# Reordered token row layout and split expert token loads in the mixture-of-experts stage

A Trainium2 kernel in raw Bass, reviewed for correctness before it was run.

## The reference

~~~python
import numpy as np
import jax
import jax.numpy as jnp
def _softmax(x, axis=-1):
    return jax.nn.softmax(x, axis=axis)
def _gelu(x):
    return jax.nn.gelu(x, approximate=True)
def _silu(x):
    return jax.nn.silu(x)
def _sigmoid(x):
    return jax.nn.sigmoid(x)
def _layernorm(x, axis=-1, eps=1e-05):
    m = jnp.mean(x, axis=axis, keepdims=True)
    v = jnp.var(x, axis=axis, keepdims=True)
    return (x - m) / jnp.sqrt(v + eps)
def _scatter_add(tgt, idx, src, axis=0):
    return tgt.at[idx].add(src)
def _segment_sum(src, seg, n):
    return jax.ops.segment_sum(src, seg, n)
kernel_name = 'mk_gps_d1_gnn_r16_ed1417'
def setup_inputs(seed: int=0):
    np.random.seed(seed)
    _w = jnp.asarray
    def _rec_inputs():
        import jax
        import jax.numpy as jnp
        _gk = jax.random.key(seed)
        x = -0.0003713 + 1 * jax.random.normal(jax.random.fold_in(_gk, 1), (3125, 256), jnp.float32)
        _s = jax.random.randint(jax.random.fold_in(_gk, 2), (25000,), 0, 3125, jnp.int32)
        _d = jax.random.randint(jax.random.fold_in(_gk, 3), (25000,), 0, 3125, jnp.int32)
        _loop = jnp.arange(3125, dtype=jnp.int32)
        src = jnp.concatenate([_s, _d, _loop])
        dst = jnp.concatenate([_d, _s, _loop])
        _o = jnp.argsort(dst, stable=True)
        src = src[_o]
        dst = dst[_o]
        edge_weight = jax.random.uniform(jax.random.fold_in(_gk, 12), (53125,), jnp.float32, 0.0, 0.999999)
        return (x, src, dst, edge_weight)
    x, src, dst, edge_weight = _rec_inputs()
    def _L0_gnn_setup():
        import jax, jax.numpy as jnp
        import numpy as np
        N = 3125
        E = 50000
        D = 256
        HD = 128
        LAYERS = 2
        HEADS = 4
        def _spmm(row, col, val, x):
            return jax.ops.segment_sum(val[:, None] * x[col], row, num_segments=N)
        key = jax.random.key(seed)
        ks = jax.random.split(key, 6)
        inputs_emb = jax.random.normal(ks[0], (N, D), dtype=jnp.float32)
        edge_row = jax.random.randint(ks[1], (E,), 0, N, dtype=jnp.int32)
        edge_col = jax.random.randint(ks[2], (E,), 0, N, dtype=jnp.int32)
        edge_val = jax.random.uniform(ks[3], (E,), dtype=jnp.float32)
        W0 = jax.random.normal(ks[4], (HD, D), dtype=jnp.float32) * (1.0 / np.sqrt(D))
        b0 = jnp.zeros((HD,), dtype=jnp.float32)
        W1 = jax.random.normal(ks[5], (HD, HD), dtype=jnp.float32) * (1.0 / np.sqrt(HD))
        b1 = jnp.zeros((HD,), dtype=jnp.float32)
        return {'inputs_emb': inputs_emb, 'W0': W0, 'b0': b0, 'W1': W1, 'b1': b1, 'edge_val': edge_val, 'edge_row': edge_row, 'edge_col': edge_col}
    _L0_gnn_all = _L0_gnn_setup()
    _L0_gnn_in = {k: v for k, v in _L0_gnn_all.items() if k in ('W0', 'b0', 'W1', 'b1')}
    del _L0_gnn_all
    def _L0_mix_setup():
        import jax, jax.numpy as jnp
        import numpy as np
        import math
        EMBED = 256
        HEADS = 4
        HEAD_DIM = EMBED // HEADS
        OUT_DIM = 256
        LN_EPS = 1e-05
        def _qkv_init(key):
            spread = math.sqrt(3.0 / EMBED)
            gain, delta = (0.01, 0.01)
            w = jax.random.uniform(key, (EMBED, EMBED), minval=-spread, maxval=spread) * gain
            return w + delta * jnp.eye(EMBED, dtype=w.dtype)
        def _layer_norm(x, g, b):
            mu = jnp.mean(x, axis=-1, keepdims=True)
            var = jnp.mean(jnp.square(x - mu), axis=-1, keepdims=True)
            return (x - mu) * jax.lax.rsqrt(var + LN_EPS) * g + b
        def _split_heads(x, B, S):
            return x.reshape(B, S, HEADS, HEAD_DIM).transpose(0, 2, 1, 3)
        key = jax.random.key(seed)
        ks = jax.random.split(key, 6)
        seq = jax.random.normal(ks[0], (4, 512, EMBED), dtype=jnp.float32)
        wq = _qkv_init(ks[1])
        wk = _qkv_init(ks[2])
        wv = _qkv_init(ks[3])
        bound = 1.0 / math.sqrt(EMBED)
        wo = jax.random.uniform(ks[4], (OUT_DIM, EMBED), minval=-bound, maxval=bound)
        bo = jax.random.uniform(ks[5], (OUT_DIM,), minval=-bound, maxval=bound)
        ln_k_g = jnp.ones((HEAD_DIM,), jnp.float32)
        ln_k_b = jnp.zeros((HEAD_DIM,), jnp.float32)
        ln_v_g = jnp.ones((HEAD_DIM,), jnp.float32)
        ln_v_b = jnp.zeros((HEAD_DIM,), jnp.float32)
        return {'seq': seq, 'wq': wq, 'wk': wk, 'wv': wv, 'wo': wo, 'bo': bo, 'ln_k_g': ln_k_g, 'ln_k_b': ln_k_b, 'ln_v_g': ln_v_g, 'ln_v_b': ln_v_b}
    _L0_mix_all = _L0_mix_setup()
    _L0_mix_in = {k: v for k, v in _L0_mix_all.items() if k in ('wq', 'wk', 'wv', 'wo', 'bo', 'ln_k_g', 'ln_k_b', 'ln_v_g', 'ln_v_b')}
    del _L0_mix_all
    def _L0_ffn_setup():
        import math
        import jax, jax.numpy as jnp
        import numpy as np
        CAPACITY_FACTOR = 1.25
        key = jax.random.key(seed)
        ks = jax.random.split(key, 5)
        B, L, D, F, E = (8, 512, 256, 1024, 8)
        h = jax.random.normal(ks[0], (B, L, D), dtype=jnp.float32)
        gate_w = jax.random.normal(ks[1], (D, E), dtype=jnp.float32) * 0.02
        gate_b = jnp.zeros((E,), dtype=jnp.float32)
        w1 = jax.random.normal(ks[2], (E, D, F), dtype=jnp.float32) * (1.0 / math.sqrt(D))
        b1 = jnp.zeros((E, F), dtype=jnp.float32)
        w2 = jax.random.normal(ks[3], (E, F, D), dtype=jnp.float32) * (1.0 / math.sqrt(F))
        b2 = jnp.zeros((E, D), dtype=jnp.float32)
        return {'h': h, 'gate_w': gate_w, 'gate_b': gate_b, 'w1': w1, 'b1': b1, 'w2': w2, 'b2': b2}
    _L0_ffn_all = _L0_ffn_setup()
    _L0_ffn_in = {k: v for k, v in _L0_ffn_all.items() if k in ('gate_w', 'gate_b', 'w1', 'b1', 'w2', 'b2')}
    del _L0_ffn_all
    return {'x': x, 'src': src, 'dst': dst, 'edge_weight': edge_weight, 'L0_gnn_W0': _L0_gnn_in['W0'], 'L0_gnn_b0': _L0_gnn_in['b0'], 'L0_gnn_W1': _L0_gnn_in['W1'], 'L0_gnn_b1': _L0_gnn_in['b1'], 'L0_mix_wq': _L0_mix_in['wq'], 'L0_mix_wk': _L0_mix_in['wk'], 'L0_mix_wv': _L0_mix_in['wv'], 'L0_mix_wo': _L0_mix_in['wo'], 'L0_mix_bo': _L0_mix_in['bo'], 'L0_mix_ln_k_g': _L0_mix_in['ln_k_g'], 'L0_mix_ln_k_b': _L0_mix_in['ln_k_b'], 'L0_mix_ln_v_g': _L0_mix_in['ln_v_g'], 'L0_mix_ln_v_b': _L0_mix_in['ln_v_b'], 'L0_ffn_gate_w': _L0_ffn_in['gate_w'], 'L0_ffn_gate_b': _L0_ffn_in['gate_b'], 'L0_ffn_w1': _L0_ffn_in['w1'], 'L0_ffn_b1': _L0_ffn_in['b1'], 'L0_ffn_w2': _L0_ffn_in['w2'], 'L0_ffn_b2': _L0_ffn_in['b2']}
def reference(x, src, dst, edge_weight, L0_gnn_W0, L0_gnn_b0, L0_gnn_W1, L0_gnn_b1, L0_mix_wq, L0_mix_wk, L0_mix_wv, L0_mix_wo, L0_mix_bo, L0_mix_ln_k_g, L0_mix_ln_k_b, L0_mix_ln_v_g, L0_mix_ln_v_b, L0_ffn_gate_w, L0_ffn_gate_b, L0_ffn_w1, L0_ffn_b1, L0_ffn_w2, L0_ffn_b2):
    import jax
    import jax.numpy as jnp
    def _L0_gnn_ref(inputs_emb, W0, b0, W1, b1, edge_val, edge_row, edge_col):
        import jax, jax.numpy as jnp
        import numpy as np
        N = 3125
        E = 50000
        D = 256
        HD = 128
        LAYERS = 2
        HEADS = 4
        def _spmm(row, col, val, x):
            return jax.ops.segment_sum(val[:, None] * x[col], row, num_segments=N)
        weights = [(W0, b0), (W1, b1)]
        h = _spmm(edge_row, edge_col, edge_val, inputs_emb)
        head_outs = []
        for _ in range(HEADS):
            outputs = h
            layer_outs = []
            for l, (W, b) in enumerate(weights):
                z = _spmm(edge_row, edge_col, edge_val, outputs)
                AxW = jax.nn.softmax(z @ W.T + b, axis=1)
                outputs = AxW if l == 0 else jnp.concatenate([AxW, AxW], axis=1)
                layer_outs.append(AxW)
            head_outs.append(jnp.concatenate(layer_outs, axis=1) + h)
        final = jnp.mean(jnp.stack(head_outs), axis=0)
        return jnp.tanh(final)
    def _L0_mix_ref(seq, wq, wk, wv, wo, bo, ln_k_g, ln_k_b, ln_v_g, ln_v_b):
        import jax, jax.numpy as jnp
        import numpy as np
        import math
        EMBED = 256
        HEADS = 4
        HEAD_DIM = EMBED // HEADS
        OUT_DIM = 256
        LN_EPS = 1e-05
        def _qkv_init(key):
            spread = math.sqrt(3.0 / EMBED)
            gain, delta = (0.01, 0.01)
            w = jax.random.uniform(key, (EMBED, EMBED), minval=-spread, maxval=spread) * gain
            return w + delta * jnp.eye(EMBED, dtype=w.dtype)
        def _layer_norm(x, g, b):
            mu = jnp.mean(x, axis=-1, keepdims=True)
            var = jnp.mean(jnp.square(x - mu), axis=-1, keepdims=True)
            return (x - mu) * jax.lax.rsqrt(var + LN_EPS) * g + b
        def _split_heads(x, B, S):
            return x.reshape(B, S, HEADS, HEAD_DIM).transpose(0, 2, 1, 3)
        B, S, _ = seq.shape
        q = _split_heads(seq @ wq.T, B, S)
        k = _split_heads(seq @ wk.T, B, S)
        v = _split_heads(seq @ wv.T, B, S)
        k = _layer_norm(k, ln_k_g, ln_k_b)
        v = _layer_norm(v, ln_v_g, ln_v_b)
        kv = jnp.einsum('bhsd,bhse->bhde', k, v) / S
        ga = jnp.einsum('bhsd,bhde->bhse', q, kv)
        ga = ga.transpose(0, 2, 1, 3).reshape(B, S, EMBED)
        return ga @ wo.T + bo
    def _L0_ffn_ref(h, gate_w, gate_b, w1, b1, w2, b2):
        import math
        import jax, jax.numpy as jnp
        import numpy as np
        CAPACITY_FACTOR = 1.25
        B, L, D = h.shape
        E = gate_w.shape[1]
        T = B * L
        C = max(1, math.ceil(CAPACITY_FACTOR * T / E))
        x = h.reshape(T, D)
        logits = x @ gate_w + gate_b
        probs = jax.nn.softmax(logits, axis=-1)
        idx = jnp.argmax(probs, axis=-1)
        prb = jnp.take_along_axis(probs, idx[:, None], axis=1)[:, 0]
        one_hot = jax.nn.one_hot(idx, E, dtype=jnp.float32)
        pos = (jnp.cumsum(one_hot, axis=0) * one_hot).sum(-1).astype(jnp.int32) - 1
        kept = pos < C
        pos_safe = jnp.where(kept, pos, C)
        buf = jnp.zeros((E, C, D), dtype=h.dtype).at[idx, pos_safe].set(x, mode='drop')
        hmid = jax.nn.relu(jnp.einsum('ecd,edf->ecf', buf, w1) + b1[:, None, :])
        ybuf = jnp.einsum('ecf,efd->ecd', hmid, w2) + b2[:, None, :]
        pos_g = jnp.minimum(pos, C - 1)
        y_tok = ybuf[idx, pos_g] * (prb * kept)[:, None]
        y = y_tok.reshape(B, L, D)
        y = jnp.nan_to_num(y, nan=0.0, posinf=10000.0, neginf=-10000.0)
        return y
    xn = _layernorm(x, axis=-1)
    x = x + _L0_gnn_ref(xn, L0_gnn_W0, L0_gnn_b0, L0_gnn_W1, L0_gnn_b1, edge_weight, src, dst) + _L0_mix_ref(xn[None], L0_mix_wq, L0_mix_wk, L0_mix_wv, L0_mix_wo, L0_mix_bo, L0_mix_ln_k_g, L0_mix_ln_k_b, L0_mix_ln_v_g, L0_mix_ln_v_b)[0]
    x = x + _L0_ffn_ref(_layernorm(x, axis=-1)[None], L0_ffn_gate_w, L0_ffn_gate_b, L0_ffn_w1, L0_ffn_b1, L0_ffn_w2, L0_ffn_b2)[0]
    return x
_drawn_inputs = setup_inputs
def setup_inputs(seed=0):
    import zlib
    import numpy as np
    out = dict(_drawn_inputs(seed))
    spreads = {'L0_gnn_b0': (0.0, 2.0),
     'L0_gnn_b1': (0.0, 2.0),
     'L0_mix_ln_k_g': (1.0, 0.6),
     'L0_mix_ln_k_b': (0.0, 0.8),
     'L0_mix_ln_v_g': (1.0, 0.6),
     'L0_mix_ln_v_b': (0.0, 0.8),
     'L0_ffn_gate_b': (0.0, 0.1),
     'L0_ffn_b1': (0.0, 0.8),
     'L0_ffn_b2': (0.0, 0.606)}
    factors = {'L0_gnn_W0': 15.929,
     'L0_gnn_W1': 64.0,
     'L0_mix_wq': 8.0,
     'L0_mix_wk': 8.0,
     'L0_mix_wv': 7.797,
     'L0_mix_wo': 7.79,
     'L0_mix_bo': 3.949}
    for name, (base, spread) in spreads.items():
        noise = np.random.default_rng([zlib.crc32(name.encode()), seed]).standard_normal(out[name].shape)
        drawn = base * np.exp(spread * noise) if base else spread * noise
        out[name] = jnp.asarray(drawn.astype(out[name].dtype))
    for name, factor in factors.items():
        out[name] = (out[name] * factor).astype(out[name].dtype)
    return out
~~~

## The kernel before

This version passed the check below.

Parts that the change does not touch are left out, as marked.

~~~python
from contextlib import ExitStack, contextmanager
import concourse.bass as bass
from concourse import mybir
from concourse.alu_op_type import AluOpType as ALU
F32 = mybir.dt.float32
BF16 = mybir.dt.bfloat16
F16 = mybir.dt.float16
I32 = mybir.dt.int32
ACT = mybir.ActivationFunctionType
AX_X = mybir.AxisListType.X
ds = bass.ds
N = 3125
E = 53125
D = 256
H = 128
P = 128
NT = 25
NE = 8
CAPX = 489
XS = 512
ROW = 2 * 256 + 2
NOWHERE = 1 << 20
F = 1024
NH = 8
HD = 64
FMAX = 3.4028234663852886e38
LAST = N - (NT - 1) * P
NP = NT * P
NR = NT + 1
EXTRA = NT
NG = NT * NR
EP = 125
ET = E // EP
WC = 18
C2 = WC // 2
WIN = P * WC
SW = NR * WC
GROUPS = ((0, 2), (2, 6), (6, 11), (11, 16), (16, 21), (21, 25))
KT = 5
OWN = 1024.0
MAGIC = float(1.5 * 2 ** 23)
CHUNK = 391
EPS = 1e-5
NWL = 18
NTR = 23
STRIPS = [list(range(4 * k, min(4 * k + 4, NT))) for k in range(7)]
NS = len(STRIPS)
UNITS = [[(j, s) for s in STRIPS[k]] for k in range(NS - 1) for j in range(NT)]
UNITS += [[(j, NT - 1) for j in range(i, min(i + 4, NT))] for i in range(0, NT, 4)]
NU = len(UNITS)
NC = 32
LEAD = NT
def strip_of(u):
    return min(u // NT, NS - 1)
def chunk_of(u):
    return u // 5
def last_unit(n):
    return min(5 * n + 4, NU - 1)
def strip_end(k):
    return NT * (k + 1) - 1 if k < NS - 1 else NU - 1
KV_LAG = 5
HOT_IT, BUILD_IT, APPLY_IT = 2, 3, 4
HN_AT = {}
for _t in range(NT - 1):
    _k, _i = _t // 4, _t % 4
    HN_AT[NT * _k + 30 + (5 * _i if _k < 5 else _i)] = _t
MIX_AT = {40 + 4 * _m: _m for _m in range(NT)}
T1_AT, M_AT = 34, 36
SINGLE = 36
def bank_of(u):
    return 0 if u <= SINGLE else u % 2
def ge(eng, semaphore, value):
    if not isinstance(value, int) or value > 0:
        eng.wait_ge(semaphore, value)
def graph_program(nc, a, out):
    ctx = ExitStack()
    with ctx:
        def sb(name, shape, dt=F32):
            return ctx.enter_context(nc.sbuf_tensor(name, shape, dt))
        def sem(name):
            return ctx.enter_context(nc.semaphore(name))
        def dram(name, shape, dt=F32):
            return nc.dram_tensor(name, shape, dt, kind="Internal").ap()
        adj_dram = dram("adj_dram", [NC, P, 5 * 512])
        xbuf_dram = dram("xbuf_dram", [NE * XS, ROW])
        XX = sb("XX", [P, NT, ROW])
        X1, XN = XX[:, :, 0:D], XX[:, :, D:2 * D]
        kp, ids = XX[:, :, 2 * D], XX[:, :, 2 * D + 1].bitcast(I32)
        XT = sb("XT", [P, 2, NP])
        HB = sb("HB", [P, NT, D])
        RY = sb("RY", [P, 6450])
        RING = sb("RING", [P, 5, 2560])
        W = sb("W", [P, 4096])
        hb = HB[:, :, :].rearrange("p t d -> p (t d)")
        xtf = XT[:, :, :].rearrange("p c n -> p (c n)")
        ring = RING[:, :, :].rearrange("p s n -> p (s n)")
        src_w = hb[:, 0:450].bitcast(I32)
        dst_w = hb[:, 450:900].bitcast(I32)
        val_w = hb[:, 900:1350]
        srcf, dstf, quo, diag, inv = (hb[:, 1350 + 90 * i:1440 + 90 * i] for i in range(5))
        grp = hb[:, 1800:2025].bitcast(BF16)
        pay = hb[:, 2025:3150].bitcast(BF16).rearrange("p (f n) -> p f n", f=5)
        rank = hb[:, 3150:3375].bitcast(F16)
        iota_s = hb[:, 3375:3609].bitcast(BF16)
        fresh = hb[:, 3609:3843].bitcast(BF16)
        iota_sp = hb[:, 3844:3870].bitcast(BF16)
        ohs = [hb[:, 3870 + 234 * i:4104 + 234 * i].bitcast(BF16) for i in range(2)]
        scan = [hb[:, 4338 + 234 * i:4572 + 234 * i].bitcast(BF16) for i in range(2)]
        ohp = [hb[:, 4806 + 234 * i:5040 + 234 * i].bitcast(BF16) for i in range(2)]
        wq_n = hb[:, 5376:5888].rearrange("p (r n) -> p r n", r=2)
        woT = hb[:, 5888:6400].rearrange("p (r n) -> p r n", r=2)
        blank = hb[:, 5376:5376 + ROW]
        recs = RY[:, 0:5 * NG].rearrange("p (f n) -> p f n", f=5)
        S0 = RY[:, 0:NT * H].rearrange("p (t n) -> p t n", n=H)
        Y = RY[:, 3250:6450].rearrange("p (t n) -> p t n", n=H)
        ohk = [RY[:, 3250 + 1152 * i:4402 + 1152 * i].bitcast(BF16) for i in range(2)]
        V = W[:, 0:2340].bitcast(BF16).rearrange("p (b n) -> p b n", b=2)
        khat = [W[:, 2340 + 512 * i:2852 + 512 * i] for i in range(2)]
        sq = W[:, 3364:3876]
        dflat = W[0:EP, 0:425].bitcast(I32)
        cmp = W[0:EP, 425:850]
        samp = W[0:EP, 850:867]
        cnt = W[0:EP, 870:895]
        base_f = W[0:1, 900:925]
        base_i = sb("base_i", [1, NT], I32)
        t1s = W[:, 2340:2852].rearrange("p (c n) -> p c n", c=2)
# ... lines 127 to 139 left out
        KC = [ring[:, 5120 + 512 * i:5632 + 512 * i] for i in range(5)] + [RY[:, 5554:6066]]
# ... lines 141 to 157 left out
        b2_b = ring[:, 6144:6144 + NE * D]
        xbs = ring[:, 8192:8192 + 8 * ROW].rearrange("p (s c f) -> p s c f", s=2, c=4)
        ybs = W[:, 0:2048].rearrange("p (s c f) -> p s c f", s=2, c=4)
        hmT = RY[:, 0:4096].rearrange("p (c f) -> p c f", c=8)
# ... lines 162 to 190 left out
        M = W[:, 3364:3876].rearrange("p (c n) -> p c n", c=2)
# ... lines 192 to 196 left out
        OHS = gate[:, 200:408].rearrange("p (t e) -> p t e", e=NE)
# ... lines 198 to 208 left out
        ps = ctx.enter_context(nc.psum_tensor("ps", [P, 8, 512], F32))
        BUILD = (0, 1)
        ACC = 3
        KVACC = 2
        RANK = 5
        MISC = 6
        PROD = 7
        HNB = 5
        MIXB = 6
        TURN = (2, 7)
        XTB = 3
        LGB = 5
        CNB = 6
# ... lines 222 to 265 left out
        s_xz = sem("s_xz")
        s_turned = sem("s_turned")
        s_xt = sem("s_xt")
        s_prod = sem("s_prod")
        s_sq = sem("s_sq")
        s_hvar = sem("s_hvar")
        s_hroot = sem("s_hroot")
        s_khat = sem("s_khat")
        s_kvt = sem("s_kvt")
        s_kacc = sem("s_kacc")
        s_ksum = sem("s_ksum")
        s_kvp = sem("s_kvp")
        s_t1 = sem("s_t1")
        s_t1v = sem("s_t1v")
        s_m = sem("s_m")
        s_mv = sem("s_mv")
        s_ald = [sem(f"s_ald{i}") for i in range(5)]
        s_zc = sem("s_zc")
        s_zev = [sem(f"s_zev{l}") for l in (0, 1)]
        s_zt = [sem(f"s_zt{l}") for l in (0, 1)]
        s_nm = [sem(f"s_nm{l}") for l in (0, 1)]
        s_ex = [sem(f"s_ex{l}") for l in (0, 1)]
        s_sm = [sem(f"s_sm{l}") for l in (0, 1)]
        s_sum = [sem(f"s_sum{l}") for l in (0, 1)]
        s_tanh = [sem(f"s_tanh{l}") for l in (0, 1)]
        s_xn2 = sem("s_xn2")
        s_gturn = sem("s_gturn")
        s_xtb = sem("s_xtb")
        s_lg = sem("s_lg")
        s_lgr = sem("s_lgr")
        s_tb = sem("s_tb")
        s_exp8 = sem("s_exp8")
        s_one8 = sem("s_one8")
        s_cnt = sem("s_cnt")
        s_cntr = sem("s_cntr")
        s_slot = sem("s_slot")
        s_disp = sem("s_disp")
        s_b2 = sem("s_b2")
        s_wl = [sem(f"s_wl{i}") for i in range(2)]
        s_xbt = sem("s_xbt")
        s_xbv = sem("s_xbv")
        s_hid = sem("s_hid")
        s_hidv = sem("s_hidv")
        s_y = sem("s_y")
        s_yv = sem("s_yv")
        s_pre = sem("s_pre")
        m_load = sem("m_load")
        m_iota = sem("m_iota")
        m_prep = sem("m_prep")
        m_pair = sem("m_pair")
        m_mm = sem("m_mm")
        m_add = sem("m_add")
        m_store = sem("m_store")
        m_kept = sem("m_kept")
        m_chunk = sem("m_chunk")
        m_app = sem("m_app")
        m_hev = sem("m_hev")
        m_hnt = sem("m_hnt")
        m_hrd = sem("m_hrd")
        s_row = sem("s_row")
        s_out = sem("s_out")
        @contextmanager
        def more_rounds(eng):
            count = eng.value_load(rounds[0:1, 0:1], min_val=1, max_val=2)
            with eng.If(count > 1):
                with eng.Fori(1, count) as k:
                    yield k
        block = ctx.enter_context(nc.Block())
        @block.sync
        def _(sp):
            flat = lambda name: a[name].rearrange("(p t) -> p t", t=ET)
            sp.dma_start(dflat, flat("dst")).then_inc(s_dst, 16)
            sp.wait_ge(s_base, 1)
            for g, (t0, t1) in enumerate(GROUPS):
                with sp.Fori(t0, t1) as j:
                    first = sp.value_load(base_i[0:1, ds(j, 1)], min_val=0, max_val=E - WIN)
                    for to, name in ((src_w, "src"), (dst_w, "dst"), (val_w, "edge_weight")):
                        sp.dma_start(to[:, ds(j * WC, WC)], a[name][ds(first, WIN)].rearrange("(p c) -> p c", c=WC)).then_inc(s_win[g], 16)
            sp.wait_ge(s_zero, 3)
            sp.dma_start(xbuf_dram.rearrange("(p c) d -> p c d", p=P), blank.unsqueeze(1).to_broadcast([P, NE * XS // P, ROW])).then_inc(s_xz, 16)
            sp.wait_ge(s_rounds, 1)
            with more_rounds(sp):
                sp.wait_ge(s_mixp, NT)
                sp.wait_ge(s_app, NU)
                sp.wait_ge(s_hnt, NT)
                for i in range(2):
                    sp.wait_ge(s_ast[i], 16 * NC // 2)
                sp.sem_inc(m_kept, 1)
                sp.dma_start(e_dst, flat("dst")).then_inc(m_load, 16)
                sp.dma_start(e_src, flat("src")).then_inc(m_load, 16)
                sp.dma_start(e_val, flat("edge_weight")).then_inc(m_load, 16)
                wide = adj_dram[0:30].rearrange("(k c) p n -> k c p n", c=5)
                def put(c, jj, last):
                    j = c * 5 + jj
                    sp.wait_ge(m_add, j + 2)
                    sp.dma_start(wide[:, ds(c, 1), :, jj * 512:(jj + 1) * 512].rearrange("k a p n -> (a p) k n"),
                                 e_tile[:, 0:6 * 512].rearrange("p (k n) -> p k n", k=6)).then_inc(m_store, 16)
                    to = adj_dram[31, :, jj * P:(jj + 1) * P] if last else adj_dram[30][:, ds(c * 5 * P + jj * P, P)]
                    sp.dma_start(to, e_tile[:, 6 * 512:NP]).then_inc(m_store, 16)
                    sp.wait_ge(m_store, j * 32 + 32)
                    sp.sem_inc(m_kept, 1)
                with sp.Fori(0, 4) as c:
                    for jj in range(5):
                        put(c, jj, False)
                for jj in range(5):
                    put(4, jj, True)
                with sp.Fori(0, 6) as k:
                    for c in range(5):
                        sp.wait_ge(m_app, k * 5 + c + 1)
                        sp.dma_start(e_chunk, adj_dram[ds(k * 5 + c, 1), :, :].rearrange("a p n -> p (a n)")).then_inc(m_chunk, 16)
                sp.wait_ge(m_app, 31)
                sp.dma_start(e_chunk, adj_dram[30]).then_inc(m_chunk, 16)
                sp.wait_ge(m_app, 32)
                sp.dma_start(e_chunk[:, 0:5 * P], adj_dram[31, :, 0:5 * P]).then_inc(m_chunk, 16)
                sp.wait_ge(m_app, 33)
                sp.wait_ge(m_hrd, NT + 1)
            def weights(e, s):
                sp.dma_start(w1s[s], a["L0_ffn_w1"][ds(e, 1), :, :].rearrange("a (c p) f -> p (a c) f", p=P)).then_inc(s_wl[s], 16)
                sp.dma_start(w2s[s], a["L0_ffn_w2"][ds(e, 1), :, :].rearrange("a (c p) f -> p (a c) f", p=P)).then_inc(s_wl[s], 16)
            def tokens(e, s):
                sp.dma_start(xbs[:, s, :, :], xbuf_dram[ds(e * XS, XS), :].rearrange("(c p) f -> p c f", p=P)).then_inc(s_wl[s], 16)
            def before(t0, t1):
                last = min(t1, NT - 1)
                sp.dma_start(out[t0 * P:last * P, :].rearrange("(t p) d -> p t d", p=P), X1[:, t0:last, :]).then_inc(s_pre, 16)
                if t1 == NT:
                    sp.dma_start(out[last * P:N, :], X1[0:LAST, last, :]).then_inc(s_pre, 16)
            for l in (0, 1):
                for q in range(NC):
                    g = l * NC + q
                    if l == 0:
                        sp.wait_ge(s_ast[q % 2], 16 * (q // 2 + 1))
                    if g == 0:
                        sp.wait_ge(s_khat, NT)
                    elif g == 1:
                        sp.wait_ge(s_bmm, NU)
                    elif g == 3:
                        sp.wait_ge(s_app, NU)
                        for i in range(2):
                            sp.wait_ge(s_ast[i], 16 * NC // 2)
                    elif g >= 5:
                        sp.wait_ge(s_zc, g - 4)
                    w = 5 * 512 if q < NC - 1 else 5 * P
                    sp.dma_start(RING[:, slot_of[g % 5], 0:w], adj_dram[q, :, 0:w]).then_inc(s_ald[g % 5], 16)
                    if g == 10:
                        sp.wait_ge(s_mixp, NT)
                        weights(0, 0)
            sp.wait_ge(s_var, NS - 1)
            before(0, 20)
            sp.wait_ge(s_zc, 2 * NC)
            weights(1, 1)
            sp.dma_start(b2_b, a["L0_ffn_b2"].rearrange("e d -> (e d)").partition_broadcast(P)).then_inc(s_b2, 16)
            sp.wait_ge(s_disp, 16 * NT)
            tokens(0, 0)
            tokens(1, 1)
            sp.wait_ge(s_var, NS + 1)
            before(20, NT)
            for e in range(NE - 2):
                sp.wait_ge(s_yv, 4 * (e + 1))
                weights(e + 2, e % 2)
                sp.wait_ge(s_out, 16 * 4 * (e + 1))
                tokens(e + 2, e % 2)
            sp.wait_ge(s_out, 16 * 4 * NE)
        @block.gpsimd
        def _(gp):
            gp.iota(ints[:, 0:NT], pattern=[[P, NT]], base=0, channel_multiplier=0).then_inc(s_const, 1)
            gp.memset(ones_f[:, :], 1.0).then_inc(s_const, 1)
            gp.memset(X1[:, NT - 1, :], 0.0).then_inc(s_zero, 1)
            gp.iota(ids, pattern=[[P, NT]], base=0, channel_multiplier=1).then_inc(s_zero, 1)
            gp.iota(ints[:, 32:32 + P], pattern=[[1, P]], base=0, channel_multiplier=0).then_inc(s_const, 1)
            gp.iota(ints[:, 160:160 + 2 * P], pattern=[[1, P], [0, 2]], base=1 + int(OWN), channel_multiplier=0).then_inc(s_const, 1)
            gp.iota(ints[:, 416:416 + SW], pattern=[[1, NR], [0, WC]], base=0, channel_multiplier=0).then_inc(s_const, 1)
            gp.iota(ints[:, 900:900 + SW], pattern=[[0, NR], [1, WC]], base=0, channel_multiplier=0).then_inc(s_const, 1)
            gp.iota(ints[:, 1400:1400 + 2 * NR], pattern=[[1, NR], [0, 2]], base=0, channel_multiplier=0).then_inc(s_const, 1)
            gp.wait_ge(s_const, 2)
            gp.affine_select(out=before_f, in_=ones_f[:, :], compare_op=ALU.is_gt, fill=0.0,
                             base=0, pattern=[[1, P]], channel_multiplier=-1).then_inc(s_const, 1)
            gp.affine_select(out=ident[:, :], in_=ones_f[:, :], compare_op=ALU.is_equal, fill=0.0,
                             base=0, pattern=[[1, P]], channel_multiplier=-1).then_inc(s_const, 1)
            gp.affine_select(out=upto[:, :], in_=ones_f[:, :], compare_op=ALU.is_ge, fill=0.0,
                             base=0, pattern=[[1, P]], channel_multiplier=-1).then_inc(s_const, 1)
            gp.wait_ge(s_w, 16 * NWL)
            for it in range(NT + 1):
                if it:
                    j = it - 1
                    w1, w2, w3 = (recs[:, f, j * NR:(j + 1) * NR] for f in (2, 3, 4))
                    gp.wait_ge(s_recrd, j + 1)
                    gp.tensor_tensor(w1, w1, w2, ALU.add).then_inc(s_wpart, 1)
                    gp.wait_ge(s_wpart, j + 1)
                    gp.tensor_tensor(w1, w1, w3, ALU.add).then_inc(s_wsum, 1)
                if it < NT:
                    gp.wait_ge(s_xn, it + 1)
                    gp.wait_ge(s_stats, NT)
                    gp.tensor_tensor(X1[:, it, :], X1[:, it, :], bo_b[:, :], ALU.add).then_inc(s_bo, 1)
            gp.wait_ge(s_mv, 1)
            gp.memset(blank, 0.0).then_inc(s_blank, 1)
            gp.wait_ge(s_blank, 1)
            gp.memset(blank[:, 2 * D + 1:ROW].bitcast(I32), NOWHERE).then_inc(s_zero, 1)
            gp.wait_ge(s_rounds, 1)
            with more_rounds(gp):
                gp.wait_ge(s_app, NU)
# ... lines 466 to 469 left out
            for k in range(NS):
                gp.wait_ge(s_slot, k + 1)
                for j in STRIPS[k]:
                    n = P if j < NT - 1 else LAST
                    gp.indirect_dma_start(xbuf_dram[:, :], bass.IndirectOffsetOnAxis(ap=sidx[0:n, j:j + 1], axis=0),
                                          XX[0:n, j, :], None, bounds_check=NE * XS - 1, oob_is_err=False).then_inc(s_disp, 16)
            gp.wait_ge(s_pre, 16 * 3)
            for e in range(NE):
                for c in range(4):
                    n = min(P, CAPX - c * P)
                    gp.wait_ge(s_row, 4 * e + c + 1)
                    gp.indirect_dma_start(out[:, :], bass.IndirectOffsetOnAxis(ap=xbs[0:n, e % 2, c, 2 * D + 1:ROW].bitcast(I32), axis=0),
                                          ybs[0:n, e % 2, c, :], None, bounds_check=N - 1, oob_is_err=False).then_inc(s_out, 16)
        @block.scalar
        def _(act):
            act.wait_ge(s_zero, 1)
            act.dma_start(X1[:, 0:NT - 1, :], a["x"][0:(NT - 1) * P, :].rearrange("(j p) d -> p j d", p=P)).then_inc(s_x, 16)
            act.dma_start(X1[0:LAST, NT - 1, :], a["x"][(NT - 1) * P:N, :]).then_inc(s_x, 16)
            half = lambda name: a[name].rearrange("(r p) n -> p r n", p=P)
            col = lambda name: a[name].rearrange("(p a) -> p a", a=1)
# ... lines 490 to 507 left out
            def normal(j):
                nc.scalar.activation(XN[:, j, :], X1[:, j, :], ACT.Identity, bias=lnb[:, j:j + 1], scale=lnr[:, j:j + 1]).then_inc(s_xn, 1)
            def turned(j):
                act.wait_ge(s_turned, j + 1)
# ... lines 512 to 631 left out
            def rows_out(e, s):
                for c in range(2):
                    act.wait_ge(s_xbt, 2 * e + c + 1)
                    nc.scalar.copy(xbT[:, s, c, :], ps[:, c, :]).then_inc(s_xbv, 1)
            def hidden(e):
# ... lines 637 to 647 left out
        def _(dve):
# ... lines 649 to 792 left out
            def mixed(m):
                dve.wait_ge(s_mixp, m + 1)
                dve.wait_ge(s_bo, m + 1)
                v.tensor_tensor(X1[:, m, :], X1[:, m, :], ps[:, MIXB, 0:D], ALU.add).then_inc(s_mrd, 1)
            def kv_tail():
                dve.wait_ge(s_kvt, NT)
# ... lines 799 to 822 left out
            for j in range(NT):
                v.bn_stats(bst[:, j, :], X1[:, j, :]).then_inc(s_stats, 1)
            dve.wait_ge(s_stats, NT)
            every_tile = slice(0, NT)
# ... lines 827 to 880 left out
            with more_rounds(dve):
# ... lines 882 to 894 left out
                with dve.Fori(0, NT) as j:
                    with dve.Fori(0, ET) as c:
                        dve.wait_ge(m_mm, j * ET + c + 1)
                        v.tensor_scalar(e_dot, iota_n[0:EP, :], e_dstf[:, ds(c, 1)], e_val[:, ds(c, 1)], ALU.is_equal, ALU.mult)
                        v.tensor_scalar(e_row, e_iota[0:EP, :], e_srcf[:, ds(c, 1)], None, ALU.is_equal).then_inc(m_pair, 1)
                    dve.wait_ge(m_mm, j * ET + ET + 1)
                    dve.wait_ge(m_pair, j * ET + ET)
# ... lines 902 to 907 left out
                def strip(k, w, chunks):
                    dve.wait_ge(m_app, chunks)
                    v.tensor_copy(hTs[0][:, :, 0:w * P], ps[:, ACC:ACC + 2, 0:w * P]).then_inc(m_hev, 1)
                    for i in range(w):
                        t = k * 4 + i
                        dve.wait_ge(m_hnt, t + 1)
                        v.tensor_copy(HB[:, ds(t, 1), :].rearrange("p a n -> p (a n)"), ps[:, HNB, 0:D])
                        v.tensor_copy(Y[:, ds(t, 1), :].rearrange("p a n -> p (a n)"), ps[:, HNB, D:D + H]).then_inc(m_hrd, 1)
                with dve.Fori(0, NS - 1) as k:
                    strip(k, 4, k * 5 + 6)
                strip(NS - 1, 1, 33)
                dve.wait_ge(m_hrd, NT + 1)
            for k in range(NS):
# ... lines 921 to 929 left out
                dve.wait_ge(s_tanh[0], k + 1)
                link(v.tensor_tensor(X1[:, t, 0:H], X1[:, t, 0:H], tbuf[b][:, 0:n, :], ALU.add))
            def biased(k):
                b, n = k % 2, len(STRIPS[k])
# ... lines 934 to 944 left out
            def finished(k):
                b, n = k % 2, len(STRIPS[k])
                t = slice(4 * k, 4 * k + n)
                dve.wait_ge(s_tanh[1], k + 1)
                link(v.tensor_tensor(X1[:, t, H:D], X1[:, t, H:D], tbuf[b][:, 0:n, :], ALU.add))
                for j in STRIPS[k]:
                    last = v.bn_stats(bst[:, j, :], X1[:, j, :])
                link(last)
                variance(t)
            def normal(k):
                rstd(slice(4 * k, 4 * k + len(STRIPS[k])), k + 2)
                for j in STRIPS[k]:
                    last = v.tensor_scalar(XN[:, j, :], X1[:, j, :], lnm[:, j:j + 1], lnr[:, j:j + 1], ALU.subtract, ALU.mult)
                last.then_inc(s_xn2, 1)
            def chosen(k):
# ... lines 960 to 978 left out
            def slotted(k):
# ... lines 980 to 993 left out
                link(v.tensor_tensor(pos, pos, keep, ALU.add))
                v.scalar_tensor_tensor(out=sidx[:, t], in0=eid, scalar=float(XS), in1=pos, op0=ALU.mult, op1=ALU.add).then_inc(s_slot, 1)
            link(v.memset(OHS[:, 0, :], 0.0))
            for k in range(1, NS - 1):
                if k >= 2:
                    chosen(k - 2)
                biased(k - 1)
                if k >= 2:
                    slotted(k - 2)
                summed(k - 1)
                finished(k - 1)
                normal(k - 1)
            a5, a6 = NS - 2, NS - 1
            chosen(a5 - 1)
            biased(a5)
            slotted(a5 - 1)
            summed(a5)
            biased(a6)
            finished(a5)
            summed(a6)
            normal(a5)
            finished(a6)
            normal(a6)
            chosen(a5)
            slotted(a5)
            chosen(a6)
            slotted(a6)
            def yblock(e, s):
                for c in range(4):
                    n = min(P, CAPX - c * P)
                    y = ybs[0:n, s, c, :]
                    dve.wait_ge(s_y, 4 * e + c + 1)
                    if e >= 2 and c == 0:
                        dve.wait_ge(s_out, 16 * 4 * (e - 1))
                    v.tensor_tensor(y, ps[0:n, 5 + c % 2, 0:D], b2_b[0:n, e * D:(e + 1) * D], ALU.add).then_inc(s_yv, 1)
                    dve.wait_ge(s_yv, 4 * e + c + 1)
                    link(v.tensor_scalar(y, y, xbs[0:n, s, c, 2 * D:2 * D + 1], None, ALU.mult))
                    v.tensor_scalar(nanm[0:n, 0, :], y, FMAX, None, ALU.is_gt)
                    v.tensor_scalar(nanm[0:n, 1, :], y, -FMAX, None, ALU.is_lt)
                    link(v.tensor_tensor(nanm[0:n, 2, :], y, y, ALU.not_equal))
                    link(v.copy_predicated(y, nanm[0:n, 0, :], big[0:n, :].to_broadcast([n, D])))
                    link(v.copy_predicated(y, nanm[0:n, 1, :], nbig[0:n, :].to_broadcast([n, D])))
                    link(v.copy_predicated(y, nanm[0:n, 2, :], zpad[0:n, :].to_broadcast([n, D])))
                    v.tensor_tensor(y, y, xbs[0:n, s, c, 0:D], ALU.add).then_inc(s_row, 1)
            dve.wait_ge(s_b2, 16)
            for e in range(NE):
                dve.wait_ge(s_wl[e % 2], 48 * (e // 2 + 1))
                yblock(e, e % 2)
        @block.tensor
        def _(pe):
            def flip(dst, src, n=P):
                return nc.tensor.transpose(dst, src, ident[0:n, 0:n])
            pe.wait_ge(s_const, 10)
            pe.wait_ge(s_cnt0, 1)
            nc.tensor.matmul(ps[0:1, 0, 0:NT], ones_f[0:EP, 0:1], cnt, start=True, stop=True).then_inc(s_tot0, 1)
            pe.wait_ge(s_w, 16 * NWL)
            for w, name in enumerate((wk_n, wv_n)):
                for r in range(2):
                    for c in range(2):
                        flip(ps[:, 4 + c, w * D + r * P:w * D + (r + 1) * P], name[:, r, c * P:(c + 1) * P]).then_inc(s_wt, 1)
            for r in range(2):
                for c in range(2):
                    flip(ps[:, 6, c * D + r * P:c * D + (r + 1) * P], wo_n[:, r, c * P:(c + 1) * P]).then_inc(s_wt, 1)
            for c in range(2):
                flip(ps[:, 7, c * P:(c + 1) * P], W0_n[:, c * P:(c + 1) * P]).then_inc(s_wt, 1)
            flip(ps[:, 7, 2 * P:3 * P], W1_n).then_inc(s_wt, 1)
            for f in range(8):
                flip(ps[:, 7, 3 * P + f * NE:3 * P + (f + 1) * NE], b1_n[:, f * P:(f + 1) * P], NE).then_inc(s_wt, 1)
            pe.wait_ge(s_constv, 1)
            pe.wait_ge(s_base, 1)
            def ranks(j):
                b = j % 2
                sc = scan[b].rearrange("p (s c) -> p s c", c=WC)
                pe.wait_ge(s_scan, j + 1)
                ge(pe, s_ranked, j)
                o = ps[:, RANK, 0:SW]
                nc.tensor.matmul(o, before[:, :], sc[:, :, WC - 1:WC].to_broadcast([P, NR, WC]), start=True, stop=False)
                nc.tensor.matmul(o, ident_b[:, :], scan[b], start=False, stop=False)
                nc.tensor.matmul(o, own_b[:, :], ohs[b], start=False, stop=True).then_inc(s_rank, 1)
            def slots(j):
                b = j % 2
                k = ohk[b].rearrange("p (c k i) -> p c k i", k=P, i=2)
                p = V[:, b, :].rearrange("p (f c s i) -> p f c s i", f=5, s=NR, i=2)
                pe.wait_ge(s_pay, j + 1)
                ge(pe, s_recrd, j)
                for c in range(WC):
                    last = nc.tensor.matmul(ps[:, MISC, 0:5 * NR], k[:, c // 2, :, c % 2], p[:, :, c // 2, :, c % 2], start=(c == 0), stop=(c == WC - 1))
                last.then_inc(s_slotted, 1)
            def turn(m):
                pe.wait_ge(s_xn, m + 1)
                ge(pe, s_xt, m)
                ge(pe, s_recrd, m - 1)
                flip(ps[:, MISC, D:D + P], XN[:, m, 0:P])
                flip(ps[:, MISC, D + P:2 * D], XN[:, m, P:2 * P]).then_inc(s_turned, 1)
            def product(m):
                pe.wait_ge(s_xt, m + 1)
# ... lines 1090 to 1118 left out
            def apply(u):
# ... lines 1120 to 1125 left out
                for i, (j, s) in enumerate(UNITS[u]):
                    for dd in range(2):
                        w = XN[:, j, dd * H:(dd + 1) * H]
                        if k < NS - 1:
                            if i == 0:
# ... lines 1131 to 1142 left out
            def nodes(ht, i):
                c0, c1 = (ht[:, c, i * P:(i + 1) * P] for c in range(2))
                flip(ps[:, HNB, 0:P], c0)
                flip(ps[:, HNB, P:2 * P], c1)
                nc.tensor.matmul(ps[:, HNB, D:D + H], c0, W0T[:, 0, :], start=True, stop=False, skip_group_check=True)
                last_of_nodes[0] = nc.tensor.matmul(ps[:, HNB, D:D + H], c1, W0T[:, 1, :], start=False, stop=True, skip_group_check=True)
# ... lines 1149 to 1193 left out
            with more_rounds(pe):
# ... lines 1195 to 1210 left out
                def rows(w, tiles, loaded):
                    pe.wait_ge(m_chunk, loaded)
                    for i, j in enumerate(tiles):
                        for dd in range(2):
                            last = nc.tensor.matmul(ps[:, ACC + dd, 0:w], XN[:, j, dd * H:(dd + 1) * H], e_chunk[:, i * w:(i + 1) * w],
                                                    start=(j == 0), stop=True, skip_group_check=True)
                    last.then_inc(m_app, 1)
# ... lines 1218 to 1258 left out
            def turns(l, k):
# ... lines 1260 to 1265 left out
                for i in range(len(STRIPS[k])):
                    o, z = ps[:, TURN[b], i * P:(i + 1) * P], zts[b][:, i * P:(i + 1) * P]
                    last = flip(o, z) if l == 0 else nc.tensor.matmul(o, z, W1T[:, :], start=True, stop=True)
                last.then_inc(s_zt[l], 1)
            def gate_turn(k):
                pe.wait_ge(s_xn2, k + 1)
                ge(pe, s_xtb, k)
                for i, j in enumerate(STRIPS[k]):
                    for c in range(2):
                        last = flip(ps[:, XTB + i // 2, i % 2 * D + c * P:i % 2 * D + (c + 1) * P], XN[:, j, c * P:(c + 1) * P])
                last.then_inc(s_gturn, 1)
            def logits(k):
                pe.wait_ge(s_xtb, k + 1)
                ge(pe, s_lgr, k)
                for i in range(len(STRIPS[k])):
                    for c in range(2):
                        last = nc.tensor.matmul(ps[:, LGB, i * NE:(i + 1) * NE], xtb[k % 2][:, i, c * P:(c + 1) * P], gate_w[:, c, :], start=(c == 0), stop=(c == 1))
                last.then_inc(s_lg, 1)
            def counts(k):
                n = len(STRIPS[k])
                pe.wait_ge(s_one8, k + 1)
                ge(pe, s_cntr, k)
                o = ps[:, CNB, 0:n * NE]
                nc.tensor.matmul(o, upto[:, :], OH8[:, 4 * k:4 * k + n, :].rearrange("p t e -> p (t e)"), start=True, stop=False)
                nc.tensor.matmul(o, ones_f[:, :], OHS[:, 4 * k:4 * k + n, :].rearrange("p t e -> p (t e)"), start=False, stop=True).then_inc(s_cnt, 1)
            def later(f, *args):
                return lambda: f(*args)
            for k in range(NS):
                strip(0, k, {7: [later(turns, 0, k - 1)]} if k else {})
            turns(0, NS - 1)
            for k in range(NS):
                inserts = {}
                if k >= 2:
                    inserts[2] = [later(logits, k - 2)]
                    inserts[10] = [later(counts, k - 2)]
                if k >= 1:
                    inserts[5] = [later(turns, 1, k - 1)]
                    if k < NS - 1:
                        inserts[23] = [later(gate_turn, k - 1)]
                strip(1, k, inserts)
            turns(1, NS - 1)
            gate_turn(NS - 2)
            logits(NS - 2)
            gate_turn(NS - 1)
            counts(NS - 2)
            logits(NS - 1)
            counts(NS - 1)
            def rows_in(e, s):
                pe.wait_ge(s_wl[s], 48 * (e // 2 + 1))
                ge(pe, s_xbv, 2 * e)
                for c in range(2):
                    for b in range(4):
                        last = flip(ps[:, c, b * P:(b + 1) * P], xbs[:, s, b, D + c * P:D + (c + 1) * P])
                    last.then_inc(s_xbt, 1)
            def up(e, s):
                pe.wait_ge(s_xbv, 2 * e + 2)
                for f in range(8):
                    ge(pe, s_hidv, 8 * e + f - 2)
                    for c in range(2):
                        last = nc.tensor.matmul(ps[:, 2 + f % 3, 0:CAPX], w1s[s][:, c, f * P:(f + 1) * P], xbT[:, s, c, 0:CAPX],
                                                start=(c == 0), stop=(c == 1))
                    last.then_inc(s_hid, 1)
            def down(e, s):
                pe.wait_ge(s_hidv, 8 * e + 8)
                for c in range(4):
                    n = min(P, CAPX - c * P)
                    ge(pe, s_yv, 4 * e + c - 1)
                    o = ps[0:n, 5 + c % 2, 0:D]
                    for f in range(8):
                        last = nc.tensor.matmul(o, hmT[:, f, c * P:c * P + n], w2s[s][:, f, :], start=(f == 0), stop=(f == 7))
                    last.then_inc(s_y, 1)
            pe.wait_ge(s_slot, NS)
            rows_in(0, 0)
            for e in range(NE):
                up(e, e % 2)
                if e + 1 < NE:
                    rows_in(e + 1, (e + 1) % 2)
                down(e, e % 2)
_INS = ["x", "src", "dst", "edge_weight", "L0_gnn_W0", "L0_gnn_b0", "L0_gnn_W1", "L0_gnn_b1", "L0_mix_wq", "L0_mix_wk", "L0_mix_wv",
        "L0_mix_wo", "L0_mix_bo", "L0_mix_ln_k_g", "L0_mix_ln_k_b", "L0_mix_ln_v_g", "L0_mix_ln_v_b", "L0_ffn_gate_w", "L0_ffn_gate_b",
        "L0_ffn_w1", "L0_ffn_b1", "L0_ffn_w2", "L0_ffn_b2"]
def kernel(**inputs):
    import numpy as np
    import concourse.bacc as bacc
    from concourse.bass_utils import run_bass_kernel_spmd
    nc = bacc.Bacc("TRN2", target_bir_lowering=False, num_devices=1)
    arrays, aps = {}, {}
    for name in _INS:
        v = np.ascontiguousarray(inputs[name])
        arrays[f"in_{name}"] = v
        aps[name] = nc.dram_tensor(f"in_{name}", v.shape, mybir.dt.from_np(v.dtype), kind="ExternalInput").ap()
    out = nc.dram_tensor("out_0", (N, D), F32, kind="ExternalOutput").ap()
# ... lines 1358 to 1361 left out
~~~

## The change

The dispatch row is rearranged so that the normalised features come first, followed by the residual, the gate probability and the node id. Each expert's token load is then split in two. The normalised half, read only by the transposes, is fetched again once those transposes finish. The residual, probability and id half is fetched under its own semaphore pair `s_res` once the scatter that reads the ids is done, so an expert's features no longer wait for the output scatter of the expert before it in the same slot.

~~~diff
--- before.py
+++ after.py
@@ -83,9 +83,9 @@
             return nc.dram_tensor(name, shape, dt, kind="Internal").ap()
         adj_dram = dram("adj_dram", [NC, P, 5 * 512])
         xbuf_dram = dram("xbuf_dram", [NE * XS, ROW])
         XX = sb("XX", [P, NT, ROW])
-        X1, XN = XX[:, :, 0:D], XX[:, :, D:2 * D]
+        XN, X1 = XX[:, :, 0:D], XX[:, :, D:2 * D]
         kp, ids = XX[:, :, 2 * D], XX[:, :, 2 * D + 1].bitcast(I32)
         XT = sb("XT", [P, 2, NP])
         HB = sb("HB", [P, NT, D])
         RY = sb("RY", [P, 6450])
@@ -301,8 +301,9 @@
         s_slot = sem("s_slot")
         s_disp = sem("s_disp")
         s_b2 = sem("s_b2")
         s_wl = [sem(f"s_wl{i}") for i in range(2)]
+        s_res = [sem(f"s_res{i}") for i in range(2)]
         s_xbt = sem("s_xbt")
         s_xbv = sem("s_xbv")
         s_hid = sem("s_hid")
         s_hidv = sem("s_hidv")
@@ -382,9 +383,11 @@
             def weights(e, s):
                 sp.dma_start(w1s[s], a["L0_ffn_w1"][ds(e, 1), :, :].rearrange("a (c p) f -> p (a c) f", p=P)).then_inc(s_wl[s], 16)
                 sp.dma_start(w2s[s], a["L0_ffn_w2"][ds(e, 1), :, :].rearrange("a (c p) f -> p (a c) f", p=P)).then_inc(s_wl[s], 16)
             def tokens(e, s):
-                sp.dma_start(xbs[:, s, :, :], xbuf_dram[ds(e * XS, XS), :].rearrange("(c p) f -> p c f", p=P)).then_inc(s_wl[s], 16)
+                sp.dma_start(xbs[:, s, :, 0:D], xbuf_dram[ds(e * XS, XS), 0:D].rearrange("(c p) f -> p c f", p=P)).then_inc(s_wl[s], 16)
+            def kept_rows(e, s):
+                sp.dma_start(xbs[:, s, :, D:ROW], xbuf_dram[ds(e * XS, XS), D:ROW].rearrange("(c p) f -> p c f", p=P)).then_inc(s_res[s], 16)
             def before(t0, t1):
                 last = min(t1, NT - 1)
                 sp.dma_start(out[t0 * P:last * P, :].rearrange("(t p) d -> p t d", p=P), X1[:, t0:last, :]).then_inc(s_pre, 16)
                 if t1 == NT:
@@ -416,15 +419,19 @@
             sp.dma_start(b2_b, a["L0_ffn_b2"].rearrange("e d -> (e d)").partition_broadcast(P)).then_inc(s_b2, 16)
             sp.wait_ge(s_disp, 16 * NT)
             tokens(0, 0)
             tokens(1, 1)
+            for s in range(2):
+                kept_rows(s, s)
             sp.wait_ge(s_var, NS + 1)
             before(20, NT)
             for e in range(NE - 2):
+                sp.wait_ge(s_xbt, 2 * (e + 1))
+                tokens(e + 2, e % 2)
                 sp.wait_ge(s_yv, 4 * (e + 1))
                 weights(e + 2, e % 2)
                 sp.wait_ge(s_out, 16 * 4 * (e + 1))
-                tokens(e + 2, e % 2)
+                kept_rows(e + 2, e % 2)
             sp.wait_ge(s_out, 16 * 4 * NE)
         @block.gpsimd
         def _(gp):
             gp.iota(ints[:, 0:NT], pattern=[[P, NT]], base=0, channel_multiplier=0).then_inc(s_const, 1)
@@ -1033,12 +1040,12 @@
                     link(v.tensor_tensor(nanm[0:n, 2, :], y, y, ALU.not_equal))
                     link(v.copy_predicated(y, nanm[0:n, 0, :], big[0:n, :].to_broadcast([n, D])))
                     link(v.copy_predicated(y, nanm[0:n, 1, :], nbig[0:n, :].to_broadcast([n, D])))
                     link(v.copy_predicated(y, nanm[0:n, 2, :], zpad[0:n, :].to_broadcast([n, D])))
-                    v.tensor_tensor(y, y, xbs[0:n, s, c, 0:D], ALU.add).then_inc(s_row, 1)
+                    v.tensor_tensor(y, y, xbs[0:n, s, c, D:2 * D], ALU.add).then_inc(s_row, 1)
             dve.wait_ge(s_b2, 16)
             for e in range(NE):
-                dve.wait_ge(s_wl[e % 2], 48 * (e // 2 + 1))
+                dve.wait_ge(s_res[e % 2], 16 * (e // 2 + 1))
                 yblock(e, e % 2)
         @block.tensor
         def _(pe):
             def flip(dst, src, n=P):
@@ -1314,9 +1321,9 @@
                 pe.wait_ge(s_wl[s], 48 * (e // 2 + 1))
                 ge(pe, s_xbv, 2 * e)
                 for c in range(2):
                     for b in range(4):
-                        last = flip(ps[:, c, b * P:(b + 1) * P], xbs[:, s, b, D + c * P:D + (c + 1) * P])
+                        last = flip(ps[:, c, b * P:(b + 1) * P], xbs[:, s, b, c * P:(c + 1) * P])
                     last.then_inc(s_xbt, 1)
             def up(e, s):
                 pe.wait_ge(s_xbv, 2 * e + 2)
                 for f in range(8):
~~~

## The check

The check is the build for the chip, then a run in the instruction-level simulator with its race detector on. The run must end, and the outputs must be finite and agree with the reference within bounds. The ways it can end:

A. it passes
B. a data race: two accesses to the same memory (SBUF, PSUM or DRAM) that nothing orders, a PSUM bank conflict among them
C. a semaphore race: a wait that different increments can meet, or an increment or clear that is not ordered with a wait and can change what the wait sees
D. deadlock or hang: instructions wait on each other for ever, whether the build finds the cycle, the simulator stops, or the run times out
E. NaN or inf turns up in an output or on the way
F. wrong values: finite, but they differ from the reference by more than the check allows
G. a read of memory that was never written or still holds another tile's data, or an access out of bounds
H. the build refuses the kernel: no space, an operand or instruction that the hardware rules do not allow, or a check of the builder such as low-precision accumulation
I. the chip stops the program with an error

## The review, before the run

**Layout.** `XN, X1 = XX[:, :, 0:D], XX[:, :, D:2 * D]` moves both views, while `kp` and `ids` keep columns 2D and 2D+1. Every visible use goes through these views or through the whole row `XX[0:n, j, :]` in the dispatch. The three places that address a loaded row by column agree with the new order:
- The transposes read `xbs[:, s, b, c * P:(c + 1) * P]`, which is XN.
- The final add reads `xbs[0:n, s, c, D:2 * D]`, which is X1.
- The probability and id columns are unmoved. `blank` is zero apart from its last column, so it still fits.

An omitted line that addresses `XX` by raw column would break this. None is visible.

**Early overwrite of xbs[s][0:D].** Only `rows_in` reads these columns. It increments `s_xbt` twice per expert, each time on the last of four transposes. `sp.wait_ge(s_xbt, 2 * (e + 1))` therefore means that both halves of expert e are read. `tokens(e + 2, e % 2)` follows that wait, so both the overwrite and the second write to the buffer are ordered.

**Overlap with readers of the other columns.** While `tokens(e+2)` lands, VectorE and the scatter may still read D:ROW of the same slot. The bytes are disjoint but interleaved at a stride of 514 elements. A detector using bounding ranges would object. The version that passed already has such a pair: the `ids` iota against the X1 load, which waits only for `s_zero` 1. Interleaving alone is therefore accepted.

**Overwrite of D:ROW.** `kept_rows(e+2)` waits for `s_out` 64(e+1). The chain is `s_res`, then VectorE reads, then `s_row`, then the indirect scatter reading ids, then `s_out`. VectorE's last read in a chunk is the add that carries `s_row`. The chain is closed, and the `s_out` wait itself is unchanged.

**s_wl counts.** Two weight loads and one token load still give 48 per expert per slot. The increments now arrive tokens first, but `rows_in` waits for the full 48, 96, 144 and 192. The first increment of the next round (48 to 64) follows `s_xbt` ≥ 2, so the wait for 48 has already passed. VectorE no longer waits on `s_wl`. It gets weights and hidden results transitively through `s_y`.

**s_res counts.** There is one load of 16 per expert, and slot s serves experts s, s+2, s+4 and s+6. The waits are `16 * (e // 2 + 1)`, or 16 to 64. The increment to 32 comes after `s_out` ≥ 64, which is after VectorE passed its wait for 16.

**Deadlock trace.**
- Sync trip 0 needs `s_xbt` 2 (`rows_in(0)`), `s_yv` 4 (`down(0)` and `yblock(0)`) and `s_out` 64.
- `rows_in(2)` follows `up(1)` and needs `tokens(2)` and `weights(2)`. Both are issued before the `s_out` wait.
- `yblock(2)` needs `kept_rows(2)`, hence only expert 0's scatter.
- That scatter needs `s_pre` 48, which is 16 from `before(0, 20)` and 32 from `before(20, NT)`. Both are issued before the loop, and `kept_rows(0)` and `kept_rows(1)` are too.
- Trip 5 needs `s_xbt` 12, from `rows_in(5)`, whose loads were issued in trip 3. No cycle appears.

**Buffers formerly held back by the token wait.** `ybs` reuse has its own `dve.wait_ge(s_out, 16 * 4 * (e - 1))`. Rewriting `xbT[s]` follows `rows_in(e+2)`, which is after `up(e)` in PE order. PSUM banks 0 and 1 keep `ge(pe, s_xbv, 2 * e)`. Weight reloads still wait for `s_yv`.

**Shapes and build.** The loads are [128, 4, 256] and [128, 4, 258] on both sides, with a contiguous last dim and no cast. `xbs` ends at 8192 + 4112 = 12304 of 12800. Two more semaphores are needed; the visible list holds about 73, and the omitted declarations are unlikely to use up the 256 on the core, of which some are reserved.

**Initialisation and numerics.** Both halves are loaded after `s_disp` 16·NT, so every row is a blank or a dispatched token. The arithmetic is unchanged.

The least trusted place is the early `tokens(e + 2, e % 2)` into a slot whose other columns are still in use. Next are the omitted lines that might assume the old order.

A 90%, B 3%, C 2%, D 1%, E 0.5%, F 2%, G 0.5%, H 1%, I 0%.

Forecast: A.

## The result

The version failed with a semaphore race.

~~~text
SemaphoreRace: Pool (I-1075) increments semaphore 224:s_out from 64 to 80 and is not ordered after SP (I-715)'s wait for it >= 64, which can be met by Pool (I-1059) (incremented it to 16), Pool (I-1063) (incremented it to 32), Pool (I-1067) (incremented it to 48), Pool (I-1071) (incremented it to 64) and also by Pool (I-1063) (incremented it to 32), Pool (I-1067) (incremented it to 48), Pool (I-1071) (incremented it to 64) and this update: on hardware the wait may pass after either.
~~~

## The repair

A later version passed the same check. Against the failing version:

~~~diff
--- before.py
+++ after.py
@@ -318,19 +318,19 @@
         m_add = sem("m_add")
         m_store = sem("m_store")
         m_kept = sem("m_kept")
         m_chunk = sem("m_chunk")
         m_app = sem("m_app")
         m_hev = sem("m_hev")
         m_hnt = sem("m_hnt")
         m_hrd = sem("m_hrd")
         s_row = sem("s_row")
-        s_out = sem("s_out")
+        s_out = [sem(f"s_out{i}") for i in range(2)]
         @contextmanager
         def more_rounds(eng):
             count = eng.value_load(rounds[0:1, 0:1], min_val=1, max_val=2)
             with eng.If(count > 1):
                 with eng.Fori(1, count) as k:
                     yield k
         block = ctx.enter_context(nc.Block())
         @block.sync
         def _(sp):
@@ -423,21 +423,22 @@
             for s in range(2):
                 kept_rows(s, s)
             sp.wait_ge(s_var, NS + 1)
             before(20, NT)
             for e in range(NE - 2):
                 sp.wait_ge(s_xbt, 2 * (e + 1))
                 tokens(e + 2, e % 2)
                 sp.wait_ge(s_yv, 4 * (e + 1))
                 weights(e + 2, e % 2)
-                sp.wait_ge(s_out, 16 * 4 * (e + 1))
+                sp.wait_ge(s_out[e % 2], 16 * 4 * (e // 2 + 1))
                 kept_rows(e + 2, e % 2)
-            sp.wait_ge(s_out, 16 * 4 * NE)
+            for i in range(2):
+                sp.wait_ge(s_out[i], 16 * 4 * NE // 2)
         @block.gpsimd
         def _(gp):
             gp.iota(ints[:, 0:NT], pattern=[[P, NT]], base=0, channel_multiplier=0).then_inc(s_const, 1)
             gp.memset(ones_f[:, :], 1.0).then_inc(s_const, 1)
             gp.memset(X1[:, NT - 1, :], 0.0).then_inc(s_zero, 1)
             gp.iota(ids, pattern=[[P, NT]], base=0, channel_multiplier=1).then_inc(s_zero, 1)
             gp.iota(ints[:, 32:32 + P], pattern=[[1, P]], base=0, channel_multiplier=0).then_inc(s_const, 1)
             gp.iota(ints[:, 160:160 + 2 * P], pattern=[[1, P], [0, 2]], base=1 + int(OWN), channel_multiplier=0).then_inc(s_const, 1)
             gp.iota(ints[:, 416:416 + SW], pattern=[[1, NR], [0, WC]], base=0, channel_multiplier=0).then_inc(s_const, 1)
@@ -480,19 +481,19 @@
                     n = P if j < NT - 1 else LAST
                     gp.indirect_dma_start(xbuf_dram[:, :], bass.IndirectOffsetOnAxis(ap=sidx[0:n, j:j + 1], axis=0),
                                           XX[0:n, j, :], None, bounds_check=NE * XS - 1, oob_is_err=False).then_inc(s_disp, 16)
             gp.wait_ge(s_pre, 16 * 3)
             for e in range(NE):
                 for c in range(4):
                     n = min(P, CAPX - c * P)
                     gp.wait_ge(s_row, 4 * e + c + 1)
                     gp.indirect_dma_start(out[:, :], bass.IndirectOffsetOnAxis(ap=xbs[0:n, e % 2, c, 2 * D + 1:ROW].bitcast(I32), axis=0),
-                                          ybs[0:n, e % 2, c, :], None, bounds_check=N - 1, oob_is_err=False).then_inc(s_out, 16)
+                                          ybs[0:n, e % 2, c, :], None, bounds_check=N - 1, oob_is_err=False).then_inc(s_out[e % 2], 16)
         @block.scalar
         def _(act):
             act.wait_ge(s_zero, 1)
             act.dma_start(X1[:, 0:NT - 1, :], a["x"][0:(NT - 1) * P, :].rearrange("(j p) d -> p j d", p=P)).then_inc(s_x, 16)
             act.dma_start(X1[0:LAST, NT - 1, :], a["x"][(NT - 1) * P:N, :]).then_inc(s_x, 16)
             half = lambda name: a[name].rearrange("(r p) n -> p r n", p=P)
             col = lambda name: a[name].rearrange("(p a) -> p a", a=1)
             for to, src in ((wk_n, half("L0_mix_wk")), (wv_n, half("L0_mix_wv")), (wo_n, half("L0_mix_wo")), (wq_n, half("L0_mix_wq")),
                             (W0_n, a["L0_gnn_W0"]), (W1_n, a["L0_gnn_W1"]), (b1_n, a["L0_ffn_b1"]), (gate_w[:, :, :], half("L0_ffn_gate_w")),
@@ -1025,19 +1026,19 @@
             slotted(a5)
             chosen(a6)
             slotted(a6)
             def yblock(e, s):
                 for c in range(4):
                     n = min(P, CAPX - c * P)
                     y = ybs[0:n, s, c, :]
                     dve.wait_ge(s_y, 4 * e + c + 1)
                     if e >= 2 and c == 0:
-                        dve.wait_ge(s_out, 16 * 4 * (e - 1))
+                        dve.wait_ge(s_out[s], 16 * 4 * (e // 2))
                     v.tensor_tensor(y, ps[0:n, 5 + c % 2, 0:D], b2_b[0:n, e * D:(e + 1) * D], ALU.add).then_inc(s_yv, 1)
                     dve.wait_ge(s_yv, 4 * e + c + 1)
                     link(v.tensor_scalar(y, y, xbs[0:n, s, c, 2 * D:2 * D + 1], None, ALU.mult))
                     v.tensor_scalar(nanm[0:n, 0, :], y, FMAX, None, ALU.is_gt)
                     v.tensor_scalar(nanm[0:n, 1, :], y, -FMAX, None, ALU.is_lt)
                     link(v.tensor_tensor(nanm[0:n, 2, :], y, y, ALU.not_equal))
                     link(v.copy_predicated(y, nanm[0:n, 0, :], big[0:n, :].to_broadcast([n, D])))
                     link(v.copy_predicated(y, nanm[0:n, 1, :], nbig[0:n, :].to_broadcast([n, D])))
                     link(v.copy_predicated(y, nanm[0:n, 2, :], zpad[0:n, :].to_broadcast([n, D])))
~~~

## Why

The fault is that the change removed the only thing that kept expert e+1's scatters behind SP's wait for expert e's scatters. All 32 scatters count on one semaphore, `s_out`. Pool issues each one after `gp.wait_ge(s_row, 4 * e + c + 1)` and waits for no earlier scatter to complete. Each adds 16, so the update from 64 to 80 is the fifth scatter, which is e = 1, c = 0. SP's wait for 64 is trip e = 0 of `sp.wait_ge(s_out, 16 * 4 * (e + 1))`.

In the passing version `tokens(e + 2, e % 2)` stood after that wait. It increments `s_wl`, and `rows_in` waits for `48 * (e // 2 + 1)`. For expert 2 that is 96, which cannot be reached without tokens(2).

On the PE the loop runs `up(e, e % 2)`, then `rows_in(e + 1, (e + 1) % 2)`, then `down(e, e % 2)`. So rows_in(2) comes before down(1) in program order.

The order was therefore:
- SP's wait for 64, then tokens(2), then `s_wl[0]` at 96.
- rows_in(2), then down(1), then `s_y` at 5.
- yblock(1), then `s_row` at 5, then the fifth scatter.

The shared count was safe through this side path, in every trip, because expert e+1's `down` always follows `rows_in(e + 2)`.

After the change, the loop holds tokens(2) behind `sp.wait_ge(s_xbt, 2 * (e + 1))`, and weights(2) behind that and the `s_yv` wait. Both precede the `s_out` wait. In that trip only `kept_rows(e + 2, e % 2)` follows it, and that gates `s_res`, hence yblock(2), not yblock(1). Later trips load for expert 3 and up, whose rows_in comes after down(1). yblock(1) needs `s_res[1]` at 16, which the load issued before the loop provides.

So the fifth scatter may run while SP still waits for 64. Scatters 1 to 4 give 64, and so do scatters 2 to 5. These are the two sets the message lists. In the second case SP passes while the first scatter is not known to be complete.

VectorE's wait `16 * 4 * (e - 1)` leans on the same count. At e = 2 it follows the `s_res[0]` wait, so it is only as sound as SP's wait.

The repair makes `s_out` a pair indexed by expert parity. SP's trip e waits for `s_out[e % 2]` at `16 * 4 * (e // 2 + 1)`. The next increment of that semaphore comes from expert e+2, whose yblock waits for kept_rows(e+2), issued after the wait. For VectorE, `s_out[s]` at `16 * 4 * (e // 2)` is next incremented by expert e's own scatters, after its own `s_row`.

Each intermediate threshold now has one possible set of increments. This is a cure, not a silencing, and it keeps the early token load. The lines that do it are Pool's `.then_inc(s_out[e % 2], 16)` and the two indexed waits. The two final waits, 256 on each semaphore, only follow from the split: the old final wait for all 512 could be met in one way only.

The runs do not show whether SP ever passes early, or what the output would then be. The detector objects to the missing order, not to a wrong value seen.

## On a chip

It could do harm on a chip: the DMA skill page reports that when two DMAs in flight share a semaphore, the later one's early engine completions can fill the count before the earlier one has landed. By the code, kept_rows(2) could then overwrite node ids, and yblock(2) could overwrite `ybs`, for a scatter of expert 0 that has not finished. No chip run is shown, and the time between the two experts' scatters may make it rare.

## The review in hindsight

The review missed the fault at "The chain is closed, and the `s_out` wait itself is unchanged." It followed expert 0's scatter into the semaphore but did not ask which other increments could meet the same 64.

It had asked that question of `s_wl` and `s_res`, showing for each that the next increment came after the wait had passed. `s_out`, whose wait kept its value while its surroundings moved, got no such check.

The decisive fact is in its own deadlock trace: rows_in(2) needs tokens(2) and weights(2), and "Both are issued before the `s_out` wait." It used this to rule out a cycle. Read the other way, it says that rows_in(2), and with it down(1) and the fifth scatter, no longer waits for `s_out`.

The section on "Buffers formerly held back by the token wait" asked the right kind of question, but only about memory and PSUM banks. Letter C got 2%. The layout, early-overwrite and deadlock checks met no contradiction in the run.

## What to carry to other kernels

When a DMA is moved ahead of a wait, list everything that was ordered after the wait through that DMA, and include later increments of the very semaphore waited on. For each intermediate wait on a count, name the next increment and show that the wait still has one possible set of increments, for instance by a path that puts the next one after the wait. A count shared by several DMAs in flight may have been safe only through a detour such as program order on another engine. One semaphore per buffer slot, as in this repair and as the DMA skill page advises, makes the order local: it is still to be shown that the slot's next increment leaves the wait one possible set of increments.
